# A change to a kernel

A Trainium2 kernel in raw Bass. Each change is traced through the code before it is run; then its result is given, and at the end why.

## The inputs

From the reference program:

~~~python
kernel_name = 'mk_decoder_postln_d1_seqx_r4_3c8a14'
~~~

The reference program's inputs, by name, type and shape:

~~~text
x: float32 [16, 128, 256]
ctx_1024: float32 [16, 128, 256]
L0_attn_wq: float32 [16, 256, 16]
L0_attn_bq: float32 [16, 1, 16]
L0_attn_wk: float32 [16, 256, 16]
L0_attn_bk: float32 [16, 1, 16]
L0_attn_wv: float32 [16, 256, 16]
L0_attn_bv: float32 [16, 1, 16]
L0_attn_wo: float32 [256, 256]
L0_attn_bo: float32 [256]
L0_xattn_w: float32 [256]
L0_xattn_u: float32 [256]
L0_ffn_Wg: float32 [8, 256]
L0_ffn_W1: float32 [8, 256, 1024]
L0_ffn_b1: float32 [8, 1024]
L0_ffn_W2: float32 [8, 1024, 256]
L0_ffn_b2: float32 [8, 256]
~~~

## The kernel

This version passes the check below. Parts that the changes do not touch are left out, as marked.

~~~python
import itertools
from contextlib import ExitStack
import concourse.bass as bass
from concourse import mybir
F32 = mybir.dt.float32
F32R = mybir.dt.float32r
F16 = mybir.dt.float16
BF16 = mybir.dt.bfloat16
ALU = mybir.AluOpType
ACT = mybir.ActivationFunctionType
AX_X = mybir.AxisListType.X
P = 128
EPS = 1e-5
def decoder_layer(nc, x, ctx_in, wq, wk, wv, wo, cols, bv, bo, wg, w1, b1, w2, b2, out):
    B, S, D = x.shape
    E, _, F = w1.shape
    H = 16
    DH = D // H
    C = D // P
    HC = H // C
    HQ = HC // 2
    FC = F // P
# ... lines 23 to 25 left out
    TOK = PAIR * S
    BOTH = 2 * TOK
    VW = DH + 1
# ... lines 29 to 32 left out
    assert S == P and C == 2 and DH == 16 and BOTH == 512 and NPAIR * PAIR == B
# ... lines 34 to 58 left out
    def splits(n, k):
        return [(n + d, i, q) for d, i, q in table(n).get(k, []) if n + d < VISITS and n + d not in KEPT]
    def loads(n, k):
        return [(n + d, i, q) for d, i, q in table(n).get(k, []) if n + d in KEPT]
# ... lines 63 to 86 left out
    with ExitStack() as ctx:
        def sb(name, shape, dt=F32):
            return ctx.enter_context(nc.sbuf_tensor(name, shape, dt))
        def sem(name):
            return ctx.enter_context(nc.semaphore(name))
        ident = sb("ident", [P, P])
        head_mask = sb("head_mask", [P, HC])
        parity = sb("parity", [P, 2])
        ramp = sb("ramp", [P, S])
        ones = sb("ones", [P, S])
# ... lines 97 to 103 left out
        decay = sb("decay", [P, 2, C])
        decay_row = sb("decay_row", [P, 2, C, S])
# ... lines 106 to 117 left out
        xt_hi = sb("xt_hi", [P, C, PAIR * S], F32R)
        xt_lo = sb("xt_lo", [P, C, PAIR * S], F32R)
        q_hi = sb("q_hi", [P, C, PAIR * S], F32R)
        q_lo = sb("q_lo", [P, C, PAIR * S], F32R)
        k_both = sb("k_both", [P, 2, C, PAIR * S])
        kd = sb("kd", [P, 2, C, 2, PAIR * S], F32R)
        v_all = sb("v_all", [P, PAIR, D])
        v_cat = sb("v_cat", [P, PAIR, H, 3 * VW], BF16)
        v_hi, v_mid, v_lo = (v_cat[:, :, :, i * VW:(i + 1) * VW] for i in range(3))
        pv_sum = sb("pv_sum", [P, 2, HC, VW])
        neg_max = sb("neg_max", [P, QUADS, HQ])
        probs = sb("probs", [P, 2, 2, HQ, S])
        pt_hi = sb("pt_hi", [P, 2, 2, HQ, S], F16)
        pt_lo = sb("pt_lo", [P, 2, 2, HQ, S], F16)
        inv_sum = sb("inv_sum", [P, UNITS, HC])
        att = sb("att", [P, PAIR, D])
# ... lines 134 to 139 stand in the diff
        rstd = sb("rstd", [P, 3, PAIR])
        ctx_t = sb("ctx_t", [P, C, PAIR, S])
        exp_k = sb("exp_k", [P, C, PAIR, S])
        exp_uk = sb("exp_uk", [P, C, PAIR, S])
        inc_a = sb("inc_a", [P, C, PAIR, S])
        inc_b = sb("inc_b", [P, C, PAIR, S])
        mix_all = sb("mix", [P, C, PAIR, S])
        x2_all = sb("x2", [P, 2, PAIR, D])
        x2t_hi = sb("x2t_hi", [P, C, 3, TOK], F32R)
        x2t_lo = sb("x2t_lo", [P, C, 3, TOK], F32R)
        logits = sb("logits", [P, PAIR, E])
        gate_all = sb("gate_all", [P, PAIR, 3, E], F32R)
        gate_t = sb("gate_t", [3 * E, TOK], F32R)
# ... lines 153 to 175 left out
        bank_two = [ctx.enter_context(nc.psum_tensor(f"bank{i}", [P, 2, 512], F32)) for i in range(2)]
        up_ps = [up_two[:, i] for i in range(2)]
        down_ps = [down_two[:, i] for i in range(2)]
        bank = [bank_two[i // 2][:, i % 2] for i in range(4)]
# ... lines 180 to 192 left out
        def by_chunk(t):
            return t.rearrange("p (c n) -> p c n", c=C)
# ... lines 195 to 207 left out
        decay_ready = sem("decay_ready")
        dve_setup = sem("dve_setup")
        decay_rows = sem("decay_rows")
# ... lines 211 to 221 left out
        q_ready = sem("q_ready")
        k_hi_ready = sem("k_hi_ready")
        k_rest_ready = sem("k_rest_ready")
        kd_ready = sem("kd_ready")
# ... lines 226 to 261 left out
        x2t_ps = sem("x2t_ps")
        x2t_hi_ready = sem("x2t_hi_ready")
        x2t_ready = sem("x2t_ready")
# ... lines 265 to 292 left out
        def first(p):
            return p == 0
        def direct(p):
            return p < DIRECT
        def second(p):
            return p == 1
        def head_banks(p):
            if second(p):
                return down_ps[0], down_ps[1], down_ps[0], up_ps[0]
            if first(p):
                return bank[0], bank[2], bank[1], up_ps[0]
            return bank[3], bank[2], bank[1], bank[3]
        def k_chunk(p, c):
            return (bank[2], down_ps[0])[c][:, 0:TOK] if first(p) else by_chunk(head_banks(p)[1])[:, c, :]
        def q_chunk(p, c):
# ... lines 308 to 313 stand in the diff
            return (down_ps[1], down_ps[1]) if first(b) else (bank[1], bank[3]) if second(b) else (bank[0], bank[0])
        def score_banks(p, u):
            if first(p) and u == 1:
                return up_two, down_two
            if second(p) and u < 2:
                return bank_two[1], down_two
            return bank_two
        def by_tile_head(t, half=0):
            return t[:, :, half * 2 * S:(half + 1) * 2 * S].rearrange("p b (a t) -> p b a t", a=2)
        def half(p, u):
            return u // 3 if first(p) else u % 2
        def turned(p, u):
            return (down_ps, up_ps, up_ps, bank[2:4])[u] if first(p) else bank[2:4] if u % 2 == 0 else bank[0:2]
        def value_bank(p, u):
            return (down_ps[0], down_ps[1], bank[0], bank[1])[u] if first(p) else bank[2 - 2 * (u % 2)]
# ... lines 329 to 332 left out
        def _(sp):
# ... lines 334 to 390 left out
            for n in range(VISITS):
                for k in range(len(ITEMS[n])):
# ... lines 393 to 399 left out
                    for p, s in steps(FIRST_ITEM[n] + k):
                        if s == X_BIAS and second(p):
                            load_x(p + 1)
                        if s == QK and p > 1 and p + 1 < NPAIR:
                            load_x(p + 1)
                        if s == WO and p + 1 < NPAIR:
# ... lines 406 to 412 left out
        def _(pe):
            def product(ps, hi, lo, rhs_hi, rhs_lo, first=True, last=True):
                nc.tensor.matmul(ps, hi, rhs_hi, start=first, stop=False)
                nc.tensor.matmul(ps, hi, rhs_lo, start=False, stop=False)
                return nc.tensor.matmul(ps, lo, rhs_hi, start=False, stop=last)
            def project(ps, which, c):
                for kc in range(C):
                    cols = slice(c * P, (c + 1) * P)
                    mm = product(ps, proj_hi[:, which, kc, cols], proj_lo[:, which, kc, cols],
                                 xt_hi[:, kc, :], xt_lo[:, kc, :], kc == 0, kc == C - 1)
                return mm
            def project_rows(ps, which, j, rows_hi, rows_lo):
                for kc in range(C):
                    rows = slice(j * S, (j + 1) * S)
                    mm = product(ps, rows_hi[:, kc, rows], rows_lo[:, kc, rows],
                                 proj_hi[:, which, kc, :], proj_lo[:, which, kc, :], kc == 0, kc == C - 1)
                return mm
            def turn(dst, src):
                for c in range(C):
                    for j in range(PAIR):
                        mm = nc.tensor.transpose(dst[:, c, j * S:(j + 1) * S], src[:, j, c * P:(c + 1) * P], ident[:])
                return mm
            def scores(p, u):
                c, j = divmod(u, PAIR)
                rows = slice(j * S, (j + 1) * S)
                if j == 0:
                    pe.wait_ge(kd_ready, C * p + c + 1)
                    pe.wait_ge(q_ready, chunk_done(p, c))
                if u == 2 and not first(p):
                    pe.wait_ge(att_ready, UNITS * p + 2)
                    if second(p - 1):
                        pe.wait_ge(x2_biased, p)
                if first(p) and u == 1:
                    pe.wait_ge(k_rest_ready, C)
                    pe.wait_ge(q_ready, C)
                    pe.wait_ge(v_step, 1)
                if first(p) and u == 2:
                    pe.wait_ge(probs_ready, 2)
                for last, (q, k) in enumerate(((q_hi, 0), (q_hi, 1), (q_lo, 0))):
                    for r in range(HC // 2):
                        at = slice(r * TWO, (r + 1) * TWO)
                        mm = nc.tensor.matmul(by_tile_head(score_banks(p, u)[r // 2], half(p, u))[:, r % 2], q[at, c, rows],
                                              kd[at, k, c, :, rows], start=last == 0, stop=last == 2)
                        if last == 2 and r % 2:
                            mm.then_inc(scores_ps, 1)
            def turn_probs(p, u):
                if first(p) and u == 0:
                    pe.wait_ge(probs_ready, 4)
                if first(p) and u == 2:
                    pe.wait_ge(pt_ready, 4)
                if first(p) and u == 3:
                    pe.wait_ge(probs_ready, QUADS)
                if not first(p) and u % 2 == 0:
                    if direct(p):
                        pe.wait_ge(probs_ready, QUADS * p + 2 * u + 4)
                    else:
                        pe.wait_ge(shifted, QUADS * (p - DIRECT) + 2 * u + 4)
                if second(p) and u == 1:
                    pe.wait_ge(route_step, 1)
                for i in range(2):
                    g = 2 * u + i
                    pe.wait_ge(probs_ready, QUADS * p + (g + 1))
                    for h in range(HQ):
                        mm = nc.tensor.transpose(by_head(turned(p, u)[i])[:, h, :], probs[:, u % 2, i, h, :], ident[:])
                    mm.then_inc(pt_ps, 1)
            def weigh_values(p, u):
# ... lines 479 to 481 left out
                if first(p) and u >= 2:
                    pe.wait_ge(probs_ready, QUADS)
                for i in range(2):
                    pe.wait_ge(pt_ready, QUADS * p + (2 * u + i + 1))
                    for h in range(HQ):
# ... lines 487 to 491 left out
                        mm = nc.tensor.matmul(ps[:, 0:2 * VW], lo, v_cat[:, j, head, 0:2 * VW], start=False, stop=True,
                                              skip_group_check=True)
                    mm.then_inc(pv_ps, 1)
            def attend(p, s):
                x_ps, k_bank, q_bank, v_bank = head_banks(p)
                if s == X:
                    pe.wait_ge(x_loaded, 16 * (p + 1))
                    if second(p):
# ... lines 500 to 502 left out
                    turn(by_chunk(x_ps), x_in).then_inc(xt_ps, 1)
                if s == QK:
# ... lines 505 to 509 left out
                    for i in range(2 * C):
                        which, c = ((1, 0)[i % 2], i // 2) if first(p) else ((1, 0)[i // C], i % C)
                        if first(p) and i < 2:
                            pe.wait_ge(proj_ready, i + 1)
                        project((q_chunk, k_chunk)[which](p, c), which, c).then_inc((q_ps, k_ps)[which], 1)
                if s == V:
                    if first(p):
# ... lines 517 to 519 left out
                if s == SCORES[0]:
                    if not first(p):
# ... lines 522 to 533 left out
                if s == ATT:
                    pe.wait_ge(att_ready, UNITS * (p + 1))
                    turn(by_chunk(bank[2]), att).then_inc(att_t_ps, 1)
                if s == WO:
                    if first(p):
                        pe.wait_ge(proj_ready, 4)
                    pe.wait_ge(att_t_ready, p + 1)
                    project_rows(by_tile(bank[3])[:, 0, :], 3, 0, att_hi, att_lo)
                    project_rows(by_tile(bank[3])[:, 1, :], 3, 1, att_hi, att_lo).then_inc(wo_ps, 1)
                if s == CTX:
                    pe.wait_ge(ctx_loaded, 16 * (p + 1))
                    turn(by_chunk(bank[1]), ctx_sb).then_inc(ctx_t_ps, 1)
                if s == Y1:
                    pe.wait_ge(y1_ready, p + 1)
                    turn(by_chunk(bank[0]), y1).then_inc(y1t_ps, 1)
                if s == BACK:
                    pe.wait_ge(mix_ready, p + 1)
                    for j in range(PAIR):
                        for c in range(C):
                            mm = nc.tensor.transpose(by_tile(bank[0])[:, j, c * P:(c + 1) * P], mix[:, c, j, :], ident[:])
                    mm.then_inc(x2_ps, 1)
# ... lines 555 to 565 stand in the diff
                        pe.wait_ge(dve_setup, DVE_SETUP)
                    if b < 2:
                        pe.wait_ge(k_rest_ready, C * (b + 2))
                    pe.wait_ge(x2t_ready, C * (b + 1))
                    for t in range(PAIR):
                        rows = slice(t * S, (t + 1) * S)
                        ps = logits_bank(b)[:, t * 2 * E:(t + 1) * 2 * E]
                        for kc in range(C):
                            nc.tensor.matmul(ps, x2t_hi[:, kc, b % 3, rows], wg_both[:, kc].rearrange("p k e -> p (k e)"),
                                             start=kc == 0, stop=False, skip_group_check=True)
                            mm = nc.tensor.matmul(ps[:, 0:E], x2t_lo[:, kc, b % 3, rows], wg_both[:, kc, 0, :],
                                                  start=False, stop=kc == C - 1, skip_group_check=True)
                    mm.then_inc(logits_ps, 1)
                if part == 4:
                    pe.wait_ge(gate_all_ready, b + 1)
                    for t in range(PAIR):
                        mm = nc.tensor.transpose(gate_banks(b)[0][0:3 * E, t * S:(t + 1) * S],
                                                 gate_all[:, t].rearrange("p k e -> p (k e)").bitcast(F32), ident[:])
                    mm.then_inc(gate_t_ps, 1)
                if part == 5:
                    pe.wait_ge(gate_t_ready, b + 1)
                    if first(b):
                        pe.wait_ge(dve_setup, DVE_SETUP)
                    for t in range(PAIR):
                        mm = nc.tensor.matmul(by_tile(gate_banks(b)[1])[:, t, :], gate_t[:, t * S:(t + 1) * S], b2_all[:], start=True, stop=True)
                    mm.then_inc(b2_ps, 1)
# ... lines 592 to 601 left out
            def up(n, u):
                unit = FIRST_UNIT[n] + u
                if u == 0:
                    for p in active(n):
                        if JOIN[p] == n:
                            pe.wait_ge(x2t_ready, C * (p + 1))
# ... lines 608 to 612 left out
                if units(n) == FC:
                    cols = slice(u * P, (u + 1) * P)
                    for kc in range(C):
                        mm = product(up_ps[unit % 2].rearrange("p (a t) -> p a t", a=2), w1h[:, kc, cols], w1l[:, kc, cols],
                                     tokens(x2t_hi, kc, n), tokens(x2t_lo, kc, n), kc == 0, kc == C - 1)
                else:
                    for k in range(2):
                        cols = slice((2 * u + k) * P, (2 * u + k + 1) * P)
                        for kc in range(C):
                            mm = product(up_ps[unit % 2][:, k * TOK:(k + 1) * TOK], w1h[:, kc, cols], w1l[:, kc, cols],
                                         tokens(x2t_hi, kc, n), tokens(x2t_lo, kc, n), kc == 0, kc == C - 1)
                mm.then_inc(up_done, 1)
            def down(n, u):
# ... lines 626 to 631 left out
                for k in range(2 // pairs):
                    c = u if pairs == 2 else 2 * u + k
                    for a in sorted(range(pairs), key=lambda a: freed(n, a)):
                        if c == 0 and freed(n, a):
                            pe.wait_ge(added, freed(n, a))
                        for j in range(PAIR):
                            cols = slice((k + a) * TOK + j * S, (k + a) * TOK + (j + 1) * S)
# ... lines 639 to 642 left out
                            mm = nc.tensor.matmul(ps, lo, w2h[:, c, :], start=False, stop=c == FC - 1 and j == PAIR - 1,
                                                  skip_group_check=True)
                mm.then_inc(down_done, 1)
            def idle_ones(times):
                for _ in range(times):
                    nc.tensor.matmul(bank[1][:, 0:S], ones[:], ones[:], start=True, stop=True)
# ... lines 649 to 651 left out
            pe.wait_ge(dve_setup, 1)
            idle_ones(6)
            pe.wait_ge(masks_made, MASKS)
            for p, s in FIRST_PE:
# ... lines 656 to 658 left out
                if (p, s) == (0, X):
                    idle_ones(3)
                if (p, s) == (0, V):
                    idle_products(bank[3], 3)
                if (p, s) == (0, W_3):
                    idle_products(bank[3], 6)
                if (p, s) == (0, CTX):
                    idle_products(bank[3], 4)
                if (p, s) == (1, V):
                    pe.wait_ge(ctx_t_ready, 1)
                    idle_products(bank[1], 22)
                if (p, s) == (0, BACK):
                    idle_products(bank[1], 14)
            for n in range(VISITS):
                for k, (kind, visit, u) in enumerate(ITEMS[n]):
# ... lines 674 to 677 left out
                    for part in FIRST_ROUTE.get(FIRST_ITEM[n] + k, []):
# ... lines 679 to 684 left out
        def _(act):
            def copy_k(p, c):
                act.wait_ge(k_ps, chunk_done(p, c))
                nc.scalar.activation(k_both[:, 0, c, :].bitcast(F32R), k_chunk(p, c), ACT.Identity, bias=bqk[:, 1, c:c + 1]).then_inc(k_hi_ready, 1)
            def copy_q(p, c):
                act.wait_ge(q_ps, chunk_done(p, c))
                nc.scalar.activation(q_hi[:, c, :], q_chunk(p, c), ACT.Identity, bias=bq_scaled[:, c:c + 1]).then_inc(q_hi_ready, 1)
            def attend(p, s):
                x_ps = head_banks(p)[0]
                if s == X:
                    act.wait_ge(xt_ps, p + 1)
                    nc.scalar.activation(xt_hi[:], by_chunk(x_ps), ACT.Copy).then_inc(xt_hi_ready, 1)
                for c in range(C):
                    if s == K_COPY:
# ... lines 699 to 704 stand in the diff
                            g = 2 * u + i
                            act.wait_ge(max_ready, QUADS * p + g + (1 if u % 2 or first(p) and u == 0 else 3))
                            if u >= 2:
                                act.wait_ge(pt_ps, QUADS * p + (g - 3))
                            for h in range(HQ):
                                a = nc.scalar.activation(probs[:, u % 2, i, h, :], by_tile_head(score_banks(p, u)[i], half(p, u))[:, h // 2, h % 2],
                                                         ACT.Exp, bias=neg_max[:, g, h:h + 1])
                            a.then_inc(probs_ready, 1)
                    if s == EXPS[u] and not direct(p):
                        for i in range(2):
                            act.wait_ge(shifted, QUADS * (p - DIRECT) + (2 * u + i + 1))
                            nc.scalar.activation(probs[:, u % 2, i], probs[:, u % 2, i], ACT.Exp).then_inc(probs_ready, 1)
                    if s == TURN[u]:
                        for i in range(2):
# ... lines 719 to 722 left out
                            nc.scalar.activation(pt_hi[:, u % 2, i], by_head(turned(p, u)[i]), ACT.Copy).then_inc(pt_hi_ready, 1)
                if s == ATT:
                    act.wait_ge(att_t_ps, p + 1)
                    nc.scalar.activation(att_hi[:], by_chunk(bank[2]), ACT.Copy).then_inc(att_hi_ready, 1)
                if s == CTX:
                    act.wait_ge(ctx_t_ps, p + 1)
                    nc.scalar.activation(ctx_t[:], by_cjt(bank[1]), ACT.Copy).then_inc(ctx_t_ready, 1)
                if s == XEXP:
                    act.wait_ge(y1t_ps, p + 1)
                    k = by_cjt(bank[0])
                    nc.scalar.activation(inc_b[:, :, :, 2:S], k[:, :, :, 1:S - 1], ACT.Exp, scale=-1.0).then_inc(exp_minus_ready, 1)
                    nc.scalar.activation(exp_k[:], k, ACT.Exp).then_inc(exp_k_ready, 1)
                    for c in range(C):
                        a = nc.scalar.activation(exp_uk[:, c], k[:, c], ACT.Exp, bias=wu[:, 1, c:c + 1])
# ... lines 737 to 743 stand in the diff
                    act.wait_ge(route_step, 5 * b + 3)
                    nc.scalar.activation(route_exps[:], logits[:], ACT.Exp).then_inc(route_exp, 1)
                if part == 4:
                    act.wait_ge(gate_t_ps, b + 1)
                    nc.scalar.activation(gate_t[:], gate_banks(b)[0][0:3 * E, 0:TOK], ACT.Copy).then_inc(gate_t_ready, 1)
            def hidden_hi(n, u):
                unit = FIRST_UNIT[n] + u
                act.wait_ge(gelu_done, unit + 1)
                if unit >= HALF:
                    act.wait_ge(down_done, unit - HALF + 1)
                nc.scalar.activation(h_hi[:, unit % HALF, :], h_all[:, unit % HALL, :], ACT.Copy).then_inc(h_hi_ready, 1)
            def hidden(n, u):
                unit, e = FIRST_UNIT[n] + u, n % E
                act.wait_ge(up_done, unit + 1)
                if unit >= HALL:
                    act.wait_ge(h_ready, unit - HALL + 1)
                for k in range(FC // units(n)):
                    col, wide = e * FC + u * FC // units(n) + k, BOTH * units(n) // FC
                    a = nc.scalar.activation(h_all[:, unit % HALL, k * wide:(k + 1) * wide],
                                             up_ps[unit % 2][:, k * wide:(k + 1) * wide],
                                             ACT.Gelu_apprx_tanh, bias=b1_all[:, col:col + 1])
                a.then_inc(gelu_done, 1)
            def split_hi(n, i, q):
                m = sequence(n, i, q)
                act.wait_ge(raw_loaded[m % RAW], 16 * (m // RAW + 1))
                if i == 1 and n > 0:
                    act.wait_ge(down_done, last_reader(n - 1, q) + 1)
                if 0 < n < E:
                    act.wait_ge(kept[i][q], 16 * 2 * n)
                nc.scalar.activation(piece((w1_hi, w2_hi)[i], i, q), raw(m, i), ACT.Copy)\
                    .then_inc((w1_hi_ready, w2_hi_ready)[i], 1)
            def split_projection(i):
                act.wait_ge(proj_loaded[i], 16)
                nc.scalar.activation(proj_hi[:, i], projections[:, i], ACT.Copy, scale=PROJ_SCALE[i]).then_inc(proj_hi_ready, 1)
            split_projection(PROJECTIONS[0])
            attend(0, X)
            for i in PROJECTIONS[1:]:
                split_projection(i)
            act.wait_ge(cols_loaded, 16 * 2)
# ... lines 783 to 797 stand in the diff
                for k, (kind, visit, u) in enumerate(ITEMS[n]):
                    for unit in up_before(FIRST_ITEM[n] + k):
                        hidden_hi(*unit)
                    if kind == "U":
                        hidden(visit, u)
                    for part in FIRST_ROUTE.get(FIRST_ITEM[n] + k, []):
                        route(0, part)
                    for p, s in steps(FIRST_ITEM[n] + k):
                        attend(p, s)
                        if s in ROUTE:
                            route(p, ROUTE.index(s))
                    for visit, i, q in splits(n, k):
                        split_hi(visit, i, q)
        @block.vector
        def _(dve):
            def low(dst, src, hi):
                return nc.vector.tensor_tensor(dst, src, hi.bitcast(F32), ALU.subtract)
# ... lines 815 to 823 left out
            def norm(src, dst, which, rstd_done, base):
                dve.wait_ge(rstd_done, base + 1)
                for j in range(len(src)):
                    i = nc.vector.tensor_scalar(dst[j], src[j], moments[:, which, j, 0:1], rstd[:, which, j:j + 1],
                                                ALU.subtract, ALU.mult)
# ... lines 829 to 831 left out
            def low_k(p, c):
                dve.wait_ge(k_hi_ready, chunk_done(p, c))
                rest(k_both[:, 1, c, :], k_chunk(p, c), bqk[:, 1, c:c + 1], k_both[:, 0, c, :]).then_inc(k_rest_ready, 1)
            def low_q(p, c):
                dve.wait_ge(q_hi_ready, chunk_done(p, c))
                rest(q_lo[:, c, :], q_chunk(p, c), bq_scaled[:, c:c + 1], q_hi[:, c, :]).then_inc(q_ready, 1)
            def diagonal(p, c):
                dve.wait_ge(k_rest_ready, C * p + c + 1)
                for a in range(2):
                    i = nc.vector.tensor_scalar(kd[:, :, c, a, :], k_both[:, :, c, :], parity[:, a:a + 1], None, ALU.mult)
                i.then_inc(kd_ready, 1)
            def scan(i, state, inc):
                for c in range(C):
                    for j in range(PAIR):
                        o = nc.vector.tensor_tensor_scan(state[:, c, j, :], decay_row[:, i, c, :], inc[:, c, j, :],
                                                         0.0, ALU.mult, ALU.add)
                return o
            def attend(p, s):
                x_ps, _, _, v_bank = head_banks(p)
                if s == X_LOW:
                    dve.wait_ge(xt_hi_ready, p + 1)
                    low(xt_lo[:], by_chunk(x_ps), xt_hi[:]).then_inc(xt_ready, 1)
                for c in range(C):
                    if s == (K_LOW if not first(p) else (K_LOW, K_LOW_1)[c]):
# ... lines 856 to 862 stand in the diff
                        dve.wait_ge(bv_loaded, 16)
                    dve.wait_ge(v_ps, p + 1)
                    for j in range(PAIR):
                        i = nc.vector.tensor_tensor(v_all[:, j], by_tile(v_bank)[:, j], bv_all[:], ALU.add)
                    i.then_inc(v_step, 1)
                for u in range(UNITS):
                    c, j = divmod(u, PAIR)
                    if s == SHIFT[u]:
                        for i in range(2):
                            g = 2 * u + i
                            dve.wait_ge(scores_ps, QUADS * p + (g + 1 if first(p) and u < 2 else 4 * (u // 2) + 4))
                            nc.vector.tensor_reduce(neg_max[:, g, :].rearrange("p (b a) -> p b a", b=2),
                                                    by_tile_head(score_banks(p, u)[i], half(p, u)), AX_X, ALU.max, negate=True).then_inc(max_ready, 1)
                        for i in range(0 if direct(p) else 2):
# ... lines 877 to 880 left out
                            nc.vector.tensor_tensor(probs[:, u % 2, i].rearrange("p (b a) t -> p b a t", b=2),
                                                    by_tile_head(score_banks(p, u)[i], half(p, u)),
                                                    neg_max[:, g, :].rearrange("p (b a o) -> p b a o", b=2, o=1).to_broadcast([P, 2, 2, S]),
# ... lines 884 to 890 left out
                    if s == VALUES[u]:
# ... lines 892 to 898 left out
                        nc.vector.tensor_tensor(att[:, j, c * P:(c + 1) * P].rearrange("p (h e) -> p h e", h=HC), rows[:, :, 0:DH],
                                                inv_sum[:, u, :].rearrange("p (h a) -> p h a", a=1).to_broadcast([P, HC, DH]),
                                                ALU.mult).then_inc(att_ready, 1)
                if s == ATT:
                    dve.wait_ge(att_hi_ready, p + 1)
                    low(att_lo[:], by_chunk(bank[2]), att_hi[:]).then_inc(att_t_ready, 1)
                if s == WO:
                    dve.wait_ge(wo_ps, p + 1)
                    dve.wait_ge(x_bo_ready, p + 1)
                    nc.vector.tensor_tensor(y1[:], by_tile(bank[3]), x_bo[:], ALU.add).then_inc(y1_sum, 1)
                    dve.wait_ge(y1_sum, p + 1)
                    moments_of([y1[:, j] for j in range(PAIR)], 0, ln1_step, p)
                if s == NORM1:
                    tiles = [y1[:, j] for j in range(PAIR)]
# ... lines 913 to 918 stand in the diff
                    dve.wait_ge(xa_step, 6 * p + 1)
                    nc.vector.tensor_tensor(mix, ctx_t[:], scan_b[:], ALU.mult).then_inc(xa_step, 1)
                    dve.wait_ge(xa_step, 6 * p + 2)
                    nc.vector.tensor_tensor(flat, flat, ramp[:].rearrange("p (a t) -> p a t", a=1).to_broadcast([P, C * PAIR, S]),
                                            ALU.add).then_inc(xa_step, 1)
                if s == RECUR[1]:
                    dve.wait_ge(exp_k_ready, p + 1)
                    nc.vector.tensor_tensor(inc_a[:, :, :, 2:S], exp_k[:, :, :, 1:S - 1], ctx_t[:, :, :, 1:S - 1],
                                            ALU.mult).then_inc(xa_step, 1)
                    dve.wait_ge(xa_step, 6 * p + 4)
                    scan(0, scan_a, inc_a).then_inc(xa_step, 1)
                if s == RECUR[2]:
                    dve.wait_ge(exps_ready, p + 1)
                    dve.wait_ge(xa_step, 6 * p + 3)
                    nc.vector.tensor_tensor(mix, mix, exp_uk[:], ALU.mult).then_inc(xa_step, 1)
                if s == RECUR[3]:
                    dve.wait_ge(xa_step, 6 * p + 6)
                    nc.vector.tensor_tensor(mix, mix, scan_a[:], ALU.add).then_inc(mix_ready, 1)
                if s == BACK:
                    dve.wait_ge(x2_ps, p + 1)
                    nc.vector.tensor_tensor(y1[:], by_tile(bank[0]), y1[:], ALU.add).then_inc(x2_sum, 1)
                    dve.wait_ge(x2_sum, p + 1)
                    moments_of([y1[:, j] for j in range(PAIR)], 1, ln2_step, p)
                if s == NORM2:
                    norm([y1[:, j] for j in range(PAIR)], [x2_all[:, p % 2, j] for j in range(PAIR)], 1, ln2_rstd, p).then_inc(x2_ready, 1)
            def over_experts(v):
# ... lines 945 to 951 stand in the diff
                    dve.wait_ge(logits_ps, b + 1)
                    halves = logits_bank(b)[:, 0:PAIR * 2 * E].rearrange("p (t k e) -> p t e k", t=PAIR, k=2)
                    nc.vector.tensor_reduce(logits[:], halves, AX_X, ALU.add).then_inc(route_step, 1)
                    dve.wait_ge(route_step, 5 * b + 1)
                    nc.vector.tensor_reduce(route_max[:], logits[:], AX_X, ALU.max, negate=True).then_inc(route_step, 1)
                    dve.wait_ge(route_step, 5 * b + 2)
                    nc.vector.tensor_tensor(logits[:], logits[:], over_experts(route_max), ALU.add).then_inc(route_step, 1)
                if part == 3:
                    dve.wait_ge(route_exp, b + 1)
                    nc.vector.tensor_reduce(route_sum[:], route_exps[:], AX_X, ALU.add).then_inc(route_step, 1)
                    dve.wait_ge(route_step, 5 * b + 4)
                    nc.vector.reciprocal(route_inv[:], route_sum[:]).then_inc(route_step, 1)
                    dve.wait_ge(route_step, 5 * b + 5)
                    nc.vector.tensor_tensor(gate[:, b % 3], route_exps[:], over_experts(route_inv), ALU.mult).then_inc(gate_ready, 1)
# ... lines 966 to 971 left out
                    low(gate_all[:, :, 1], gate[:, b % 3], gate_all[:, :, 0]).then_inc(gate_all_ready, 1)
                if part == 5:
                    dve.wait_ge(b2_ps, b + 1)
                    nc.vector.tensor_tensor(x2_all[:, b % 2], by_tile(gate_banks(b)[1]), x2_all[:, b % 2], ALU.add).then_inc(x2_biased, 1)
            def hidden_lo(n, u):
                unit = FIRST_UNIT[n] + u
                dve.wait_ge(h_hi_ready, unit + 1)
                low(h_lo[:, unit % HALF, :], h_all[:, unit % HALL, :], h_hi[:, unit % HALF, :]).then_inc(h_ready, 1)
            def add_expert(n):
                dve.wait_ge(down_done, FIRST_UNIT[n + 1])
                for a, p in enumerate(ring(n)):
# ... lines 983 to 986 left out
                    for t in range(PAIR):
                        nc.vector.scalar_tensor_tensor(out=acc[:, p % 2, t, :], in0=by_tile(down_ps[down_banks(n)[a]])[:, t, :],
                                                       scalar=gate[:, p % 3, t, n % E:n % E + 1],
                                                       in1=x2_all[:, p % 2, t, :] if n == JOIN[p] else acc[:, p % 2, t, :],
                                                       op0=ALU.mult, op1=ALU.add).then_inc(added, 1)
            def split_lo(n, i, q):
                m = sequence(n, i, q)
                dve.wait_ge((w1_hi_ready, w2_hi_ready)[i], G * turn_of(n) + q + 1)
                low(piece((w1_lo, w2_lo)[i], i, q), raw(m, i), piece((w1_hi, w2_hi)[i], i, q))\
# ... lines 996 to 1003 left out
            def split_projection(i):
                dve.wait_ge(proj_hi_ready, PROJECTIONS.index(i) + 1)
                nc.vector.scalar_tensor_tensor(out=proj_lo[:, i], in0=projections[:, i], scalar=PROJ_SCALE[i],
                                               in1=proj_hi[:, i].bitcast(F32), op0=ALU.mult, op1=ALU.subtract).then_inc(proj_ready, 1)
            nc.vector.memset(ones[:], 1.0).then_inc(dve_setup, 1)
# ... lines 1009 to 1013 left out
            dve.wait_ge(dve_setup, 1)
            nc.vector.tensor_tensor_scan(ramp[:], ones[:], ones[:], 0.0, ALU.mult, ALU.add).then_inc(dve_setup, 1)
            dve.wait_ge(dve_setup, 2)
            nc.vector.tensor_scalar(ramp[:], ramp[:], -2.0, 0.0, ALU.add, ALU.max)
            dve.wait_ge(masks_made, MASKS)
            nc.vector.tensor_reduce(parity[:], head_mask[:].rearrange("p (g a) -> p a g", a=2), AX_X, ALU.add).then_inc(parity_ready, 1)
            dve.wait_ge(parity_ready, 1)
            split_projection(PROJECTIONS[0])
            attend(0, X_LOW)
            for i in PROJECTIONS[1:]:
                split_projection(i)
            for p, s in FIRST_DVE:
                attend(p, s)
                if first(p) and s == SETUP_AT:
                    dve.wait_ge(act_setup, 3)
                    dve.wait_ge(masks_made, MASKS + 2)
                    low(wg_both[:, :, 1, :], wg_raw[:], wg_both[:, :, 0, :])
                    nc.vector.tensor_scalar(b2_raw[:], b2_raw[:], third[:, 0:1], None, ALU.mult)
                    nc.vector.tensor_scalar(third[:, 1:2], third[:, 0:1], -2.0, 1.0, ALU.mult, ALU.add).then_inc(dve_setup, 1)
# ... lines 1033 to 1045 stand in the diff
                for k in range(len(ITEMS[n])):
                    for done, left in ended(FIRST_ITEM[n] + k - 1):
                        add_expert(done)
                        for p in left:
                            finish(p, 0)
                    for unit in up_before(FIRST_ITEM[n] + k):
                        hidden_lo(*unit)
                    for part in FIRST_ROUTE.get(FIRST_ITEM[n] + k, []):
                        route(0, part)
                    for p, s in steps(FIRST_ITEM[n] + k):
                        attend(p, s)
                        if s in ROUTE:
# ... lines 1058 to 1067 left out
        def _(pool):
# ... lines 1069 to 1075 left out
            def attend(p, s):
                if s == X_BIAS:
                    pool.wait_ge(x_loaded, 16 * (p + 1))
                    if not first(p):
# ... lines 1080 to 1083 left out
                if s == WO:
                    root(0, PAIR, ln1_step, ln1_eps, ln1_rstd, p)
                if s == V_SPLIT:
                    if second(p):
                        pool.wait_ge(x2t_ready, C)
# ... lines 1089 to 1096 left out
                if s == BACK:
# ... lines 1098 to 1105 left out
            nc.gpsimd.memset(ident[:], 0.0).then_inc(masks_made, 1)
# ... lines 1107 to 1110 left out
            nc.gpsimd.affine_select(out=ident[:], in_=ident[:], compare_op=ALU.not_equal, fill=1.0,
# ... lines 1112 to 1122 left out
            for p, s in FIRST_POOL:
                attend(p, s)
                for i, q in FIRST_SPLIT_LOW.get((p, s), []):
# ... lines 1126 to 1134 left out
(X, X_LOW, X_BIAS, QK, K_COPY, Q_COPY, K_LOW, Q_LOW, DIAG_0, DIAG_1, V, V_ADD, V_SPLIT,
 S_0, S_1, S_2, S_3, M_0, M_1, M_2, M_3, E_0, E_1, E_2, E_3, T_0, T_1, T_2, T_3, W_0, W_1, W_2, W_3,
 ATT, CTX, WO, NORM1, Y1, XEXP, REC_0, REC_1, REC_2, REC_3, BACK, NORM2,
 R_TURN, R_LOGITS, R_MAX, R_GATE, R_GATE_T, R_BIAS, K_LOW_1, Q_LOW_1) = range(53)
DIAGONAL = (DIAG_0, DIAG_1)
SCORES, SHIFT = (S_0, S_1, S_2, S_3), (M_0, M_1, M_2, M_3)
EXPS, TURN, VALUES = (E_0, E_1, E_2, E_3), (T_0, T_1, T_2, T_3), (W_0, W_1, W_2, W_3)
RECUR = (REC_0, REC_1, REC_2, REC_3)
ROUTE = (R_TURN, R_LOGITS, R_MAX, R_GATE, R_GATE_T, R_BIAS)
JOIN = (0, 5, 9, 13, 17, 21, 25, 29)
STEADY = {X: -66, X_LOW: -65, X_BIAS: -65, QK: -63, K_COPY: -63, Q_COPY: -63, K_LOW: -62, DIAG_0: -62, Q_LOW: -61, V: -60,
          V_ADD: -59, V_SPLIT: -58, S_0: -57, M_0: -57, S_1: -57, M_1: -57, DIAG_1: -53, E_0: -52, E_1: -52, T_0: -49, T_1: -48, W_0: -45, W_1: -43,
          S_2: -41, M_2: -41, S_3: -41, M_3: -41, E_2: -36, E_3: -36, T_2: -33, T_3: -32, W_2: -29, W_3: -27,
# ... lines 1148 to 1158 stand in the diff
HALL, HALF, RAW = 3, 4, 12
NORM3_AFTER, STORE_AFTER = 3, 5
FIRST_PIECES = [(0, 0, 0), (0, 0, 1), (0, 0, 2), (0, 0, 3), (0, 1, 0), (0, 1, 1), (0, 1, 2)]
FREE_FIRST = {0: [(0, 1, 3)], 1: [(1, 0, 0)], 2: [(1, 0, 1)], 3: [(1, 0, 2)]}
FREE = [[{0: [(0, 0, 3)], 1: [(1, 0, 0)], 2: [(0, 1, 0)], 3: [(0, 1, 1)], 4: [(1, 0, 1)], 5: [(0, 1, 2)], 6: [(1, 0, 2)],
          7: [(0, 1, 3)]},
         {0: [(0, 0, 3)], 2: [(0, 1, 0)], 3: [(0, 1, 1)], 4: [(1, 0, 0)], 5: [(0, 1, 2)], 7: [(0, 1, 3)], 8: [(1, 0, 1)],
          11: [(1, 1, 0)], 12: [(1, 0, 2)], 15: [(1, 1, 1)], 16: [(1, 0, 3)]}],
        [{1: [(1, 0, 0)], 2: [(0, 1, 2)], 3: [(1, 0, 1)], 5: [(1, 0, 2)], 6: [(0, 1, 3)]},
# ... lines 1168 to 1185 stand in the diff
DVE_SETUP = 4
def kernel(**inputs):
    import numpy as _np
    import concourse.bacc as _bacc
    from concourse.bass_utils import run_bass_kernel_spmd as _run
    a = {k.replace("L0_", ""): _np.asarray(v) for k, v in inputs.items()}
    D = a["x"].shape[2]
    E, F = a["ffn_b1"].shape
    by_in = lambda w: w.transpose(1, 0, 2).reshape(D, D)
    laid = {
        "x": a["x"], "ctx": a["ctx_1024"],
        "wq": by_in(a["attn_wq"]), "wk": by_in(a["attn_wk"]), "wv": by_in(a["attn_wv"]), "wo": a["attn_wo"].T,
# ... lines 1198 to 1212 left out
~~~

## The check

Each version is built for the chip and then run in the instruction-level simulator with its race detector on. The run must end, and the outputs must be finite and agree with the reference within bounds. A version can fail by a data race, a semaphore race, a deadlock, NaN or inf, wrong values, a read of memory that it has not written, or a refusal by the build. The simulator fills memory that was never written with NaN and refuses most reads of bytes that still belong to an earlier tile. The race detector takes semaphore waits and drains, with what follows from them, as order. Queue order serves between TensorE's matmuls and transposes, except in the row-tile case below; on another engine it does not order a compute instruction's write after an earlier compute instruction's read, whatever the distance. It also counts as data races, when nothing orders them, two engines on one PSUM bank and 32-partition quadrant, reads included; two matmuls from different row tiles of one tiling mode into one bank and quadrant; and two Pool instructions in which different Q7 cores both read or both write the same 16 partitions, the cores being counted from each operand's start partition. A wait on an engine's compute instruction covers its earlier compute instructions. Most reads of SBUF or PSUM bytes last written under another tensor's name are refused, padding included.

## Change 1, to the kernel above

~~~diff
--- before.py
+++ after.py
@@ -134,6 +134,7 @@
         att_hi = sb("att_hi", [P, C, PAIR * S], F32R)
         att_lo = sb("att_lo", [P, C, PAIR * S], F32R)
         y1 = sb("y1", [P, PAIR, D])
+        spare = sb("spare", [P, 1])
         stats = sb("stats", [P, PAIR, 6])
         moments = sb("moments", [P, 3, PAIR, 2])
         var_eps = sb("var_eps", [P, 3, PAIR])
@@ -308,6 +309,8 @@
             return (bank[1], down_ps[1])[c][:, 0:TOK] if first(p) else by_chunk(head_banks(p)[2])[:, c, :]
         def chunk_done(p, c):
             return C * p + (c + 1 if first(p) else C)
+        def back_bank(b, c):
+            return by_chunk(bank[0])[:, c, :] if second(b) else bank[c][:, 0:TOK]
         def logits_bank(b):
             return bank[0] if first(b) else bank[2]
         def gate_banks(b):
@@ -555,11 +558,9 @@
             def route(b, part):
                 if part == 0:
                     pe.wait_ge(x2_ready, b + 1)
-                    if second(b):
-                        pe.wait_ge(q_ready, C * (b + 2))
                     for c in range(C):
                         for t in range(PAIR):
-                            mm = nc.tensor.transpose(bank[c][:, t * S:(t + 1) * S], x2_all[:, b % 2, t, c * P:(c + 1) * P], ident[:])
+                            mm = nc.tensor.transpose(back_bank(b, c)[:, t * S:(t + 1) * S], x2_all[:, b % 2, t, c * P:(c + 1) * P], ident[:])
                         mm.then_inc(x2t_ps, 1)
                 if part == 1:
                     if first(b):
@@ -699,6 +700,11 @@
                         copy_k(p, c)
                     if s == Q_COPY or s == K_COPY and first(p):
                         copy_q(p, c)
+                    if s == DIAGONAL[c] and second(p):
+                        act.wait_ge(k_rest_ready, C * (p + 1))
+                        for a in range(2):
+                            i = nc.scalar.activation(kd[:, :, c, a, :], k_both[:, :, c, :], ACT.Copy, scale=parity[:, a:a + 1])
+                        i.then_inc(kd_ready, 1)
                 for u in range(UNITS):
                     if s == EXPS[u] and direct(p):
                         for i in range(2):
@@ -737,7 +743,10 @@
                     a.then_inc(exps_ready, 1)
             def route(b, part):
                 if part == 0:
-                    for c in range(C):
+                    if second(b):
+                        act.wait_ge(x2t_ps, C * (b + 1))
+                        nc.scalar.activation(x2t_hi[:, :, b % 3, :], by_chunk(bank[0]), ACT.Copy).then_inc(x2t_hi_ready, C)
+                    for c in range(0 if second(b) else C):
                         act.wait_ge(x2t_ps, C * b + (c + 1))
                         nc.scalar.activation(x2t_hi[:, c, b % 3, :], bank[c][:, 0:TOK], ACT.Copy).then_inc(x2t_hi_ready, 1)
                 if part == 3:
@@ -783,15 +792,26 @@
             nc.scalar.activation(bq_scaled[:], bqk[:, 0, :], ACT.Copy, scale=DH ** -0.5).then_inc(act_setup, 1)
             act.wait_ge(act_setup, 1)
             for p, s in FIRST_ACT:
+                if s == R_TURN:
+                    nc.scalar.activation(spare[:], ones[:, 0:1], ACT.Gelu_apprx_tanh)
                 attend(p, s)
                 if first(p) and s == V:
                     nc.scalar.activation(decay[:, 0, :], wu[:, 0, :], ACT.Exp, scale=-1.0)
                     nc.scalar.activation(decay[:, 1, :], wu[:, 0, :], ACT.Exp).then_inc(decay_ready, 1)
+                    act.wait_ge(decay_ready, 1)
+                    act.wait_ge(dve_setup, 1)
+                    for i in range(2):
+                        for c in range(C):
+                            a = nc.scalar.activation(decay_row[:, i, c, :], ones[:], ACT.Copy, scale=decay[:, i, c:c + 1])
+                    a.then_inc(decay_rows, 1)
+                    for i, q in FIRST_SPLIT[(0, V)]:
+                        split_hi(0, i, q)
                     act.wait_ge(consts_loaded, 16 * CONSTS)
                     nc.scalar.activation(b2_hi[:], b2_raw[:], ACT.Copy).then_inc(act_setup, 1)
                     nc.scalar.activation(wg_both[:, :, 0, :], wg_raw[:], ACT.Copy).then_inc(act_setup, 1)
-                for i, q in FIRST_SPLIT.get((p, s), []):
-                    split_hi(0, i, q)
+                if s != V:
+                    for i, q in FIRST_SPLIT.get((p, s), []):
+                        split_hi(0, i, q)
                 if s in ROUTE:
                     route(p, ROUTE.index(s))
             for n in range(VISITS):
@@ -856,7 +876,7 @@
                         low_k(p, c)
                     if s == (Q_LOW if not first(p) else (Q_LOW, Q_LOW_1)[c]):
                         low_q(p, c)
-                    if s == DIAGONAL[c]:
+                    if s == DIAGONAL[c] and not second(p):
                         diagonal(p, c)
                 if s == V_ADD:
                     if first(p):
@@ -913,6 +933,8 @@
                     norm(tiles, tiles, 0, ln1_rstd, p).then_inc(y1_ready, 1)
                 if s == RECUR[0]:
                     flat = mix.rearrange("p c j t -> p (c j) t")
+                    if first(p):
+                        dve.wait_ge(decay_rows, 1)
                     dve.wait_ge(exp_minus_ready, p + 1)
                     dve.wait_ge(ctx_t_ready, p + 1)
                     scan(1, scan_b, inc_b).then_inc(xa_step, 1)
@@ -945,7 +967,10 @@
                 return v[:].rearrange("p (t a) -> p t a", a=1).to_broadcast([P, PAIR, E])
             def route(b, part):
                 if part == 0:
-                    for c in range(C):
+                    if second(b):
+                        dve.wait_ge(x2t_hi_ready, C * (b + 1))
+                        low(x2t_lo[:, :, b % 3, :], by_chunk(bank[0]), x2t_hi[:, :, b % 3, :]).then_inc(x2t_ready, C)
+                    for c in range(0 if second(b) else C):
                         dve.wait_ge(x2t_hi_ready, C * b + (c + 1))
                         low(x2t_lo[:, c, b % 3, :], bank[c][:, 0:TOK], x2t_hi[:, c, b % 3, :]).then_inc(x2t_ready, 1)
                 if part == 2:
@@ -1033,13 +1058,6 @@
                     dve.wait_ge(dve_setup, DVE_SETUP - 1)
                     nc.vector.scalar_tensor_tensor(out=b2_all[:], in0=b2_hi[:].bitcast(F32), scalar=third[:, 1:2], in1=b2_raw[:],
                                                    op0=ALU.mult, op1=ALU.add).then_inc(dve_setup, 1)
-                if first(p) and s == DECAY_AT:
-                    dve.wait_ge(decay_ready, 1)
-                    for i in range(2):
-                        for c in range(C):
-                            a = nc.vector.tensor_scalar(decay_row[:, i, c, :], ones[:], decay[:, i, c:c + 1], None, ALU.mult)
-                    a.then_inc(decay_rows, 1)
-                    dve.wait_ge(decay_rows, 1)
                 if s in ROUTE:
                     route(p, ROUTE.index(s))
             for n in range(VISITS):
@@ -1148,11 +1166,11 @@
           ATT: -24, CTX: -23, WO: -21, NORM1: -19, Y1: -18, XEXP: -18, REC_0: -18, REC_1: -16, REC_2: -14, REC_3: -13,
           BACK: -9, NORM2: -7, R_TURN: -5, R_LOGITS: -3, R_MAX: -2, R_GATE: 0, R_GATE_T: 3, R_BIAS: 5}
 EARLY = [
-    {E_0: 0, E_1: 1, T_0: 2, T_1: 3, W_0: 5, W_1: 6, X_BIAS: 6, S_2: 8, M_2: 8, S_3: 8, M_3: 8, E_2: 10, E_3: 11, T_2: 14, T_3: 15, W_2: 17, W_3: 18, ATT: 20, CTX: 20,
-     WO: 22, NORM1: 24, Y1: 26, XEXP: 26, REC_0: 26, REC_1: 27, REC_2: 28, REC_3: 28, BACK: 31, NORM2: 31, R_TURN: 33,
-     R_LOGITS: 35, R_MAX: 36, R_GATE: 41, R_GATE_T: 50, R_BIAS: 51},
-    {X: 24, X_LOW: 25, X_BIAS: 27, QK: 28, K_COPY: 28, Q_COPY: 28, K_LOW: 30, Q_LOW: 31, DIAG_0: 33, V: 32, V_ADD: 34, V_SPLIT: 35,
-     S_0: 37, M_0: 37, S_1: 37, M_1: 37, DIAG_1: 40, E_0: 41, E_1: 42, T_0: 44, T_1: 45, W_0: 48, W_1: 49, S_2: 53, M_2: 53, S_3: 53, M_3: 53, E_2: 57, E_3: 58,
+    {E_0: 3, E_1: 3, X_BIAS: 6, T_0: 7, T_1: 8, W_0: 10, W_1: 11, S_2: 13, M_2: 13, S_3: 13, M_3: 13, E_2: 15, E_3: 15, T_2: 17, T_3: 18, W_2: 20, W_3: 21,
+     ATT: 22, CTX: 22, WO: 23, NORM1: 25, Y1: 26, XEXP: 26, REC_0: 27, REC_1: 28, REC_2: 29, REC_3: 29, BACK: 31, NORM2: 32, R_TURN: 34,
+     R_LOGITS: 36, R_MAX: 37, R_GATE: 41, R_GATE_T: 50, R_BIAS: 51},
+    {X: 25, X_LOW: 26, X_BIAS: 27, QK: 29, K_COPY: 29, Q_COPY: 29, K_LOW: 30, Q_LOW: 32, DIAG_0: 33, V: 32, V_ADD: 35, V_SPLIT: 36,
+     S_0: 38, M_0: 38, S_1: 38, M_1: 38, DIAG_1: 40, E_0: 41, E_1: 41, T_0: 44, T_1: 45, W_0: 48, W_1: 49, S_2: 53, M_2: 53, S_3: 53, M_3: 53, E_2: 57, E_3: 57,
      T_2: 60, T_3: 61, W_2: 64, W_3: 65, ATT: 68, CTX: 69, WO: 71, NORM1: 73, Y1: 76, XEXP: 76, REC_0: 76, REC_1: 77, REC_2: 79,
      REC_3: 80, BACK: 84, NORM2: 85, R_TURN: 87, R_LOGITS: 89, R_MAX: 90, R_GATE: 91, R_GATE_T: 95, R_BIAS: 97}]
 LAG = 3
@@ -1168,18 +1186,18 @@
          {2: [(0, 1, 2)], 3: [(1, 0, 0)], 6: [(0, 1, 3)], 7: [(1, 0, 1)], 10: [(1, 1, 0)], 11: [(1, 0, 2)], 14: [(1, 1, 1)],
           15: [(1, 0, 3)]}]]
 FIRST_PE = ([(0, s) for s in (X, QK, V, S_0, S_1, S_2, S_3, T_0, T_1, W_0, T_2, W_1, T_3, W_2)]
-            + [(1, X), (0, W_3), (0, ATT), (0, CTX), (0, WO), (1, QK), (0, Y1), (1, V), (0, BACK), (0, R_TURN), (1, S_0), (1, S_1)])
-FIRST_ACT = ([(0, s) for s in (K_COPY, V, E_0, E_1, E_2, T_0, T_1, E_3, T_2, T_3)]
-             + [(1, X), (0, ATT), (0, CTX), (1, K_COPY), (0, XEXP), (1, Q_COPY), (0, R_TURN)])
-FIRST_DVE = ([(0, s) for s in (K_LOW, DIAG_0, Q_LOW, K_LOW_1, Q_LOW_1, DIAG_1, M_0, V_ADD, M_1, M_2, M_3, T_0, T_1, W_0, W_1, T_2, T_3, W_2)]
+            + [(1, X), (0, W_3), (0, ATT), (0, CTX), (0, WO), (1, QK), (0, Y1), (1, V), (0, BACK), (1, S_0), (1, S_1), (0, R_TURN)])
+FIRST_ACT = ([(0, s) for s in (K_COPY, V, E_0, E_1, T_0, E_2, T_1, E_3, T_2, T_3)]
+             + [(1, X), (0, ATT), (0, CTX), (1, K_COPY), (0, XEXP), (1, Q_COPY), (1, DIAG_0), (1, DIAG_1), (0, R_TURN)])
+FIRST_DVE = ([(0, s) for s in (K_LOW, DIAG_0, Q_LOW, K_LOW_1, Q_LOW_1, DIAG_1, V_ADD, M_0, M_1, M_2, M_3, T_0, T_1, W_0, W_1, T_2, T_3, W_2)]
              + [(0, W_3), (1, X_LOW), (0, ATT), (0, WO), (0, NORM1), (1, K_LOW), (0, REC_0), (0, REC_1), (0, REC_2), (0, REC_3), (1, V_ADD),
-                (0, BACK), (1, DIAG_0), (0, NORM2), (1, Q_LOW), (0, R_TURN), (1, DIAG_1), (1, M_0), (1, M_1)])
+                (0, BACK), (1, Q_LOW), (0, NORM2), (0, R_TURN), (1, M_0), (1, M_1)])
 FIRST_POOL = [(0, V_SPLIT), (0, X_BIAS), (0, WO), (0, BACK), (1, V_SPLIT)]
-FIRST_ROUTE = {0: [1], 1: [2, 3], 6: [4], 8: [5]}
-FIRST_SPLIT = {(0, V): [(0, 0), (0, 1), (0, 2)], (0, E_1): [(0, 3), (1, 0), (1, 1), (1, 2)]}
+FIRST_ROUTE = {0: [1], 1: [2], 3: [3], 8: [4], 10: [5]}
+FIRST_SPLIT = {(0, V): [(0, 0), (0, 1), (0, 2)], (0, T_3): [(0, 3), (1, 0), (1, 1), (1, 2)]}
 FIRST_SPLIT_LOW = {(0, X_BIAS): [(0, 0), (0, 1), (0, 2), (0, 3), (1, 0), (1, 1), (1, 2)]}
-SETUP_AT, DECAY_AT = ATT, M_3
-DIRECT = 3
+SETUP_AT = ATT
+DIRECT = 1
 PROJECTIONS = (1, 0, 2, 3)
 PROJ_SCALE = (0.25, 1.0, 1.0, 1.0)
 MASKS = 6
~~~

### Trace

1. Hunks in order.
- New SBUF `spare` [P,1].
- `back_bank`: pair 1 turns x2 into the two halves of `bank[0]`; others use `bank[c]`.
- PE route part 0: drops the `q_ready` wait for b=1.
- ACT: writes `kd` for pair 1 and increments `kd_ready`.
- ACT route part 0, b=1: one copy, `x2t_hi_ready` += C.
- ACT start: Gelu into `spare`; `decay_row`, `decay_rows`; splits moved.
- DVE: no `diagonal` for pair 1; waits `decay_rows` at RECUR[0]; one `low` with `x2t_ready` += C; old decay block removed.
- Tables: EARLY, FIRST_*, FIRST_ROUTE; DIRECT 3 to 1; DECAY_AT gone.

2. `spare`: `ACT.Gelu_apprx_tanh` reads `ones[:, 0:1]`. DVE writes `ones` with the first `dve_setup` increment, and ACT passes `act.wait_ge(dve_setup, 1)` at (0, V), before (0, R_TURN). Nothing reads `spare`. Four bytes of growth is small.

3. `decay_row` on ACT. `decay` is written by two Exps, the second incrementing `decay_ready`. ACT waits `decay_ready` 1, which covers both. The scale is a [P,1] operand, legal for ACTIVATE. The reader is `scan`; DVE waits `decay_rows` 1 before `scan(1, ...)`, and RECUR[1] follows it. DECAY_AT has no printed use left. Closed.

4. `kd` for pair 1. Does ACT see its inputs? `act.wait_ge(k_rest_ready, C * (p + 1))` = 4 comes from DVE `low_k(1, 1)`, which itself waited for ACT's `k_hi_ready`. DVE wrote `parity` earlier. Source [P,2,256] matches `kd[:, :, c, a, :]`. Old readers of `kd` are pair 0's scores: DVE's M_3 waited for `scores_ps` 8 before K_LOW(1), so `k_rest_ready` 4 covers them. Closed.

5. `kd_ready` now has two incrementing engines. DVE makes 1, 2; ACT makes 3, 4 after `k_rest_ready` 4, which lies behind DVE's DIAG_1(0). DVE makes 5 at item 33, after pair 1's M_2 and M_3 at 13 waited for `scores_ps` 16, whose matmuls waited `kd_ready` 3 and 4. Every handover is ordered, so no semaphore race.

6. First-phase cycle? PE: BACK(0), S_0(1), S_1(1), R_TURN(0). S_0 needs `kd_ready` 3 (ACT DIAG_0) and `q_ready` 4. ACT's Q_COPY, DIAG_0 and DIAG_1 precede its R_TURN(0), with (0, XEXP) before them needing PE's Y1, which is earlier. DVE's Q_LOW(1) stands before NORM2(0) and R_TURN(0). PE's R_TURN(0) needs `x2_ready` 1 from NORM2, before M_0(1). No cycle in printed waits; lines 522 to 533 are left out.

7. Banks for S_0(1): `bank_two[1]` and `down_two`. Banks 2 and 3 were read for ATT(0) and WO(0), both before DVE's Q_LOW(1). `down_ps` reads by K_LOW(1) and Q_LOW(1) are also covered by `q_ready` 4. R_TURN(0) writes banks 0 and 1, disjoint. M_0(1) waits `scores_ps` 8+4=12, so S_1 is finished before the DVE reads either bank. Closed.

8. Pair 0 order. ACT: E_0, E_1, T_0, E_2. PE's T_0 needs `probs_ready` 4 only, and S_2 needs 2; both are met before ACT's T_0. E_2 waits `pt_ps` 1 and 2 from T_0. V_ADD before M_0 needs `v_ps` 1, issued before S_0. E_2 with g=4 waits `max_ready` 7: DVE may be at g=7 in `bank_two[1]`, while ACT reads `bank_two[0]`. Closed.

9. Splits: ACT does (0,3), (1,0..2) at (0, T_3). Pool waits for them after X_BIAS(0). Pool's V_SPLIT(0) is earlier, so W_0 has its values, and ACT's T_3 needs nothing that Pool does later. The order of pieces is unchanged, so the counts hold.

10. DIRECT = 1. Pair 1: DVE shifts produce `shifted` 1..8, with base QUADS*(1-1)=0. ACT waits 2u+i+1. PE's T_0(1) waits 4, after both u=0 and u=1 were read out of banks 2 and 3; T_2 waits 8. Pair 2 waits 8 and 12. DVE's write of `probs` for pair 1 comes after DVE's own T_3(0) and W_3(0), which cover pair 0's transposes. For u=2 at item 13, `pt_ps` comes from T_0 at 7; the wait itself may lie in lines 877 to 880, left out. Arithmetic consistent.

11. Pair 1's x2 turn at 34 into `bank[0]`. Its last reader is BACK at 31 on DVE, covered by `x2_ready` 2. The dropped `q_ready` 6 guarded `bank[1]`, pair 2's q bank, which is no longer written here. `low` waits `x2t_hi_ready` 4, so ACT and DVE do not read the bank together; ACT waits `x2t_ps` 4, so PE has finished. Next, R_LOGITS at 36 makes PE wait `x2t_ready` 4 before S_0(2) at 38 rewrites `bank[0]`. Shapes [P,2,256] agree.

12. R_LOGITS(1) also waits `k_rest_ready` 6: K_LOW(2) at 30 gives it. R_MAX(1) at 37 reads `bank[2]`, and S_0(2) at 38 overwrites it. Printed waits (`kd_ready` 5 at 33, `q_ready` 6 at 32) do not cover that read; lines 522 to 533 hold the remaining wait and are left out. The relative order of R_MAX and S_0 is unchanged.

13. Increment by C=2 on a compute instruction. The Trainium skill's key constraints (Kernel Development and Optimization) say compute semaphores increment by 1. Counts are consistent: 2 becomes 4, all waits for the turned x2 of pair 1 and later are for 4 or higher. Whether the builder refuses a step of 2 is not printed. A real but unproven risk.

14. FIRST_ROUTE: part 5 moves from item 8 to 10. It adds the b2 term into `x2_all`, which `add_expert(0)` reads as `in1`. Is it still earlier? With LAG 3 and four units for a single pair, U0 U1 U2 U3 U4 D0 D1 U5 D2 U6 D3 ends visit 0 at item 10; the add comes at item 11, after. Another order, D before U, would end at 9 and put the add before part 5. The ITEMS builder is left out, so this is a tight spot without a shown fault. Part 3 at item 3 precedes either. Part 4 at item 8 on `down_ps[1]` waits `gate_all_ready` 1, which follows DVE's M_1(1) reads.

15. Gate banks of pair 1 at 50 and 51: banks 1 and 3, between W_1(2) at 49 and S_2(2) at 53, which waits `x2_biased` 2. The pt reads of both banks are covered by `pt_ready` waits in W_0 and W_1. Closed.

16. Weighing: no printed line shows a fault. The riskiest new access is the x2 turn of pair 1 into `bank[0]`, closed by `pe.wait_ge(x2_ready, b + 1)` before and `pe.wait_ge(x2t_ready, C * (b + 1))` after. Remaining doubts are the increment of 2 and the later b2 addition. The forecast is a pass.

Verdict before the run: it passes the check (chance of passing: 76 in 100).

### Result

The version passed the check. It also gave the right result on a Trainium2 chip.

## Why change 1 passed

A near version failed with a data race:

~~~text
PsumBankConflict: PSUM bank conflict (core 0): Activation READ(bank0) and the earlier PE WRITE(bank0) both use PSUM bank 4, partitions 0-31, and nothing orders them: the earlier instruction is PE instruction #962 and engine Activation is only synchronized with PE instructions through #960.
Prior Instruction I-2419 :  PE Matmult out=[dt.float32@bank0_set+384:[[1024, 128], [1, 128]]] in=[dt.float32@ident_set:[[128, 128], [1, 128]], dt.float32@x2_set+896:[[1024, 128], [1, 128]]] start_tensor_calc=True stop_tensor_calc=True is_transpose=True tile_size=(128, 128) tile_position=(0, 0)  update:S[x2t_ps]++1
[cut]
~~~

From that version to this one:

~~~diff
--- before.py
+++ after.py
@@ -744,7 +744,10 @@
             def route(b, part):
                 if part == 0:
-                    for c in range(C):
+                    if second(b):
+                        act.wait_ge(x2t_ps, C * (b + 1))
+                        nc.scalar.activation(x2t_hi[:, :, b % 3, :], by_chunk(bank[0]), ACT.Copy).then_inc(x2t_hi_ready, C)
+                    for c in range(0 if second(b) else C):
                         act.wait_ge(x2t_ps, C * b + (c + 1))
-                        nc.scalar.activation(x2t_hi[:, c, b % 3, :], back_bank(b, c), ACT.Copy).then_inc(x2t_hi_ready, 1)
+                        nc.scalar.activation(x2t_hi[:, c, b % 3, :], bank[c][:, 0:TOK], ACT.Copy).then_inc(x2t_hi_ready, 1)
                 if part == 3:
                     act.wait_ge(route_step, 5 * b + 3)
@@ -965,7 +968,10 @@
             def route(b, part):
                 if part == 0:
-                    for c in range(C):
+                    if second(b):
+                        dve.wait_ge(x2t_hi_ready, C * (b + 1))
+                        low(x2t_lo[:, :, b % 3, :], by_chunk(bank[0]), x2t_hi[:, :, b % 3, :]).then_inc(x2t_ready, C)
+                    for c in range(0 if second(b) else C):
                         dve.wait_ge(x2t_hi_ready, C * b + (c + 1))
-                        low(x2t_lo[:, c, b % 3, :], back_bank(b, c), x2t_hi[:, c, b % 3, :]).then_inc(x2t_ready, 1)
+                        low(x2t_lo[:, c, b % 3, :], bank[c][:, 0:TOK], x2t_hi[:, c, b % 3, :]).then_inc(x2t_ready, 1)
                 if part == 2:
                     dve.wait_ge(logits_ps, b + 1)
~~~

The tight place is `bank[0]` in pair 1's route part 0. `back_bank(b, c)` puts both chunk turns of pair 1 into the two halves of that one bank, while pair 0 uses `bank[0]` and `bank[1]`. PE increments `x2t_ps` once per chunk, so a reader that starts after the first chunk meets PE still writing the second half.

The near version did this: ACT waited `x2t_ps` for C * b + (c + 1), which is 3 for b=1, c=0, and then read `back_bank(b, c)`. Its message names an Activation READ of bank0 against a PE transpose that writes bank0 at +384 from `x2` at +896, which is chunk 1, t=1 of pair 1. That is PE #962, with ACT synchronized only through #960.

This version waits `act.wait_ge(x2t_ps, C * (b + 1))`, which is 4, before one copy of the whole bank. DVE's `low` waits `dve.wait_ge(x2t_hi_ready, C * (b + 1))`, also 4, which that copy alone supplies, so ACT has left the bank before DVE reads it. The deciding rule comes from the check and the message, two engines on one PSUM bank and 32-partition quadrant; the PSUM page supports it, adding that disjoint columns of a bank still collide.

The trace in hindsight. Step 11 decided it: `x2t_ps` 4 before ACT's copy, `x2t_hi_ready` 4 before DVE's read, and `x2_ready` 2 before PE's write. The near run confirms that this wait carries the order.

Step 8 is incomplete: "DVE may be at g=7 in `bank_two[1]`, while ACT reads `bank_two[0]`" covers g=4 only. The wait g + 3 gives 7 and 8 for g=4 and g=5, and ACT's g=5 reads `bank_two[1]` only after DVE's 8th reduction, so it closes.

Step 10 has a false count: "Pair 2 waits 8 and 12". With `QUADS * (p - DIRECT) + 2 * u + 4`, QUADS = 8 and DIRECT = 1, PE's T_0(2) waits `shifted` 12 and T_2(2) waits 16. Pair 1's 4 and 8 are right, and the right counts for pair 2 are consistent too, because pair 2's shifts produce `shifted` 9 to 16.

Steps 12 and 14 left doors open on unprinted lines (522 to 533, the ITEMS builder), and step 10 left one on lines 877 to 880. The pass shows no fault there in the simulator. Step 13's door is settled too: the build accepts an increment of 2, and the chip run was right.

To carry over. When outputs that went to separate PSUM banks are packed into one, on the same 32-partition quadrants, and the writer does not wait for the readers between its writes, check that every reader on another engine waits for the last of those writes into that bank, not for its own chunk, and that the two readers are ordered with each other.
